# A change to a kernel

A Trainium2 kernel in raw Bass. Each change is traced through the code before it is run; then its result is given, and at the end why.

## The inputs

From the reference program:

~~~python
kernel_name = 'mk_adaln_d1_jaxref_r4_91c680'
~~~

The reference program's inputs, by name, type and shape:

~~~text
L0_attn_x: float32 [16, 512, 256]
L0_attn_Wq: float32 [512, 256]
L0_attn_Wkv_down: float32 [64, 256]
L0_attn_Wk_up: float32 [512, 64]
L0_attn_Wv_up: float32 [512, 64]
L0_attn_Wo: float32 [256, 512]
L0_ffn_Wr: float32 [256, 8]
L0_ffn_br: float32 [8]
L0_ffn_W1: float32 [8, 256, 1024]
L0_ffn_b1: float32 [8, 1024]
L0_ffn_W2: float32 [8, 1024, 256]
L0_ffn_b2: float32 [8, 256]
L0_ffn_gamma: float32 [256]
L0_ffn_beta: float32 [256]
L0_ffn_token_mask: int32 [4, 512]
L0_c: float32 [16, 256]
L0_wmod: float32 [256, 1536]
~~~

## The kernel

This version passes the check below. Parts that the changes do not touch are left out, as marked.

~~~python
import math
from contextlib import ExitStack
import concourse.bass as bass
from concourse import mybir
F32, F32R, F16 = mybir.dt.float32, mybir.dt.float32r, mybir.dt.float16
U32, I32 = mybir.dt.uint32, mybir.dt.int32
ALU, ACT, AX = mybir.AluOpType, mybir.ActivationFunctionType, mybir.AxisListType
P = 128
NB, T, D = 16, 512, 256
H, R = 8, 64
KC = D // P
TC = T // P
NT = NB * T
NCH = NT // P
E, F = 8, 1024
CAP = -(-NT * 5 // (E * 4))
BLK = 256
SPARES = BLK
EPS = 1e-5
UNITS = H * TC
BIG = 127 * P
NDIG, HALF_BITS, BASE, BY_DVE = 10, 15, 8, 4
EARLY = NB - 2
QUART = NT // 4
NBLV = CAP // BLK
def weight(d):
    return float(BASE ** (NDIG // 2 - 1 - d % (NDIG // 2)) << (HALF_BITS if d < NDIG // 2 else 0))
class Stream:
    def __init__(self, sem, per, step, base):
        self.sem, self.per, self.step, self.base = sem, per, step, base
    def done(self, ins):
        ins.then_inc(self.sem, self.step)
    def wait(self, eng, b, k):
        value = b * (self.per * self.step) + (k + 1) * self.step + self.base
        if not isinstance(value, int) or value > self.base:
            eng.wait_ge(self.sem, value)
def start(eng, streams):
    for stream in streams:
        if stream.base:
            eng.sem_inc(stream.sem, stream.base)
def snap(eng, x):
    return x if isinstance(x, int) else eng.snap(x)
class PairStream:
    def __init__(self, sem, parity):
        self.sem, self.parity = sem, parity
    def done(self, ins):
        ins.then_inc(self.sem, 16)
    def wait(self, eng, b):
        eng.wait_ge(self.sem, b * 8 + (16 - 8 * self.parity))
class TopTwo:
    STEPS, EXP_FROM, EXP_TO = 20, 7, 12
    def __init__(self, m, batches, wide, small, s_dd, s_exp):
        self.b, self.n = batches, batches.stop - batches.start
        self.logits = m["LOGITS"][:, :, batches, :]
        self.eq, self.oh1, self.oh2, self.l2 = (x.rearrange("p (q b e) -> p q b e", q=TC, e=E) for x in wide)
        self.m1, self.m2, self.i1, self.i2, self.ex, self.w1, self.w2, self.den = (x.rearrange("p (q b) -> p q b", q=TC) for x in small)
        self.rank = m["RANK8"][:, :].unsqueeze(1).unsqueeze(1).broadcast_to([P, TC, self.n, E])
        self.s_dd, self.s_exp = s_dd, s_exp
    def each(self, x):
        return x.unsqueeze(3).broadcast_to([P, TC, self.n, E])
    def exponential(self, act):
        act.wait_ge(self.s_dd, 1)
        act.activation(self.ex, self.den, ACT.Exp).then_inc(self.s_exp, 1)
    def step(self, dve, k, link):
        L, eq, oh1, oh2, l2 = self.logits, self.eq, self.oh1, self.oh2, self.l2
# ... lines 66 to 79 left out
        elif k == 7:
            link(dve.tensor_tensor(self.den, self.m2, self.m1, ALU.subtract))
            dve.sem_inc(self.s_dd, 1)
        elif k == 8:
# ... lines 84 to 90 left out
        elif k == 12:
            dve.wait_ge(self.s_exp, 1)
            link(dve.tensor_scalar(self.den, self.ex, 1.0, None, ALU.add))
        elif k == 13:
            link(dve.reciprocal(self.w1, self.den))
        elif k == 14:
            link(dve.tensor_tensor(self.w2, self.ex, self.w1, ALU.mult))
# ... lines 98 to 108 left out
    def __init__(self, eng, sem):
        self.eng, self.sem, self.n = eng, sem, 0
    def __call__(self, ins):
        ins.then_inc(self.sem, 1)
        self.n += 1
        self.eng.wait_ge(self.sem, self.n)
def hi_lo_matmul(eng, out, lhs, rhs, first=True, last=True):
    eng.matmul(out, lhs[0], rhs[0], start=first, stop=False)
    eng.matmul(out, lhs[0], rhs[1], start=False, stop=False)
    return eng.matmul(out, lhs[1], rhs[0], start=False, stop=last)
def build_program(nc, ap, out):
    top = ExitStack()
    with top:
        def sb(name, shape, dt=F32, ctx=top):
            return ctx.enter_context(nc.sbuf_tensor(name, shape, dt))
        def sem(name, ctx=top):
            return ctx.enter_context(nc.semaphore(name))
        PS = top.enter_context(nc.psum_tensor("PS", [P, 8, 512], F32))
        h2_dram = nc.dram_tensor("h2_rows", [NT + SPARES, D + E], F32).ap()
        acc_dram = nc.dram_tensor("acc_rows", [NT + SPARES, D], F32).ap()
        mod_dram = nc.dram_tensor("mod_rows", [NB, 5, D], F32).ap()
# ... lines 130 to 139 left out
            def sba(name, shape, dt=F32):
                return sb(name, shape, dt, attn)
# ... lines 142 to 147 left out
                    ("SA", [P, KC, NB], F32), ("CA1", [P, KC, NB], F32),
                    ("K2", [P, 2, T], F32R), ("Q2", [P, H, T], F32R),
                    ("V1", [P, 2, TC, R], F32), ("ONE", [P, R], F32)):
                m[k] = sba(k, shape, dt)
            m["s_xin"] = [PairStream(sem(f"xin{j}"), j) for j in range(2)]
            attention(nc, ap, m, sem, sba)
        m["GBG"], m["s_gbg"] = sb("GBG", [P, NB, D]), sem("tgbg")
        m["INFO"], m["GATEp"] = sb("INFO", [1, 3 * E + 2], I32), sb("GATEp", [P, 7])
        m["s_w1"], m["s_w2"], m["s_b"] = Stream(sem("fw1"), 1, 16, 0), Stream(sem("fw2"), 1, 16, 0), sem("fb")
        with nc.Block() as block:
            with ExitStack() as kept:
                def sbk(name, shape, dt=F32):
                    return sb(name, shape, dt, kept)
                m["IDX"] = sbk("IDX", [P, E * CAP // P], U32)
                m["W1F"], m["W2F"] = sbk("W1F", [P, KC, F]), sbk("W2F", [P, F // P, D])
                m["B1R"], m["B2"] = sbk("B1R", [E * F // P, P]), sbk("B2", [P, E, D])
                expert_tiles(m, sem, sbk)
                with ExitStack() as tiles, nc.allow_low_precision(reason="counts of at most 512 are exact in 16 bits"):
                    route(nc, ap, m, sem, lambda name, shape, dt=F32: sb(name, shape, dt, tiles), block)
                with ExitStack() as tiles:
                    experts(nc, ap, m, sem, lambda name, shape, dt=F32: sb(name, shape, dt, tiles), block)
            with ExitStack() as tiles:
                last_norm(nc, out, m, sem, lambda name, shape, dt=F32: sb(name, shape, dt, tiles), block)
def attention(nc, ap, m, sem, sb):
    PS, IDENT, X1, LOGITS = m["PS"], m["IDENT"], m["X1"], m["LOGITS"]
    AH, AL, DH, DL, GH, GL, WR, BR = (m[k] for k in ("AH", "AL", "DH", "DL", "GH", "GL", "WR", "BR"))
    x_rows = ap["L0_attn_x"].rearrange("b (c p) n -> p (b c) n", p=P)
    NHI, NLO = sb("NHI", [P, KC, T], F32R), sb("NLO", [P, KC, T], F32R)
    MODB = sb("MODB", [P, 4, D])
    K1, K2 = sb("K1", [P, 2, T], F32R), m["K2"]
    V1, ONE = m["V1"], m["ONE"]
    Q1, Q2 = sb("Q1", [P, H, T], F32R), m["Q2"]
    NMAX, MROW = sb("NMAX", [P, 2, 2 * TC]), sb("MROW", [2 * TC, P], F32R)
    PF, SF = sb("PF", [P, 2 * TC, T]), sb("SF", [P, 2, 2, T])
    SPAN = (NB - 4) * TC * D
    def late(offset, *shape, rows=P):
        size = math.prod(shape)
        assert offset + size <= SPAN
        flat = X1[0:rows, 4 * TC:NCH, :].rearrange("p c n -> p (c n)")[:, offset:offset + size]
        if len(shape) == 2:
            return flat.rearrange("p (j n) -> p j n", j=shape[0])
        return flat
    WQ, WK, WD = late(0, H, D, rows=R), late(2048, H, R, rows=R), late(2560, D, rows=R)
    C, SG, ST = late(2816, D, rows=NB), late(3072, D, rows=NB), late(3328, KC, NB)
    DIFF, DIFM = late(3360, P).bitcast(I32), late(3488, P).bitcast(I32)
    WM, WO, WV = late(3616, KC, 6 * D), late(6688, KC, H * R), late(7712, H // 2, R)
    WOT, GB, MR = late(8224, H // 2, D), late(9248, 2, D, rows=NB), late(9760, 5, D, rows=NB)
    MA = late(11040, 2, D, rows=NB)
    SIGN, COUNT, MID2 = late(11680, BASE), late(11688, BASE), late(11696, 2, BASE)
    ECOLI = late(11712, 1).bitcast(I32)
    ZERO = MODB[:, :, :].rearrange("p j n -> p (j n)")[:, 0:D + E]
    silu_ps = PS[:, 0, 0:KC * NB].rearrange("p (k b) -> p k b", k=KC)
    modt_ps = PS[:, 1, 0:4 * NB].rearrange("p (j b) -> p j b", j=4)
    wdt_ps = PS[:, 2, 0:KC * R].rearrange("p (k r) -> p k r", k=KC)
    def pair_ps(j):
        return PS[:, 3 * (j // 2), (j % 2) * D:(j % 2 + 1) * D]
    s_c, s_wmt, s_wa, s_wm, s_wo, s_gb, s_wr = (sem(x) for x in ("s_c", "s_wmt", "s_wa", "s_wm", "s_wo", "s_gb", "s_wr"))
    s_id, s_zero, s_const, s_keypad, s_pad, s_diff, s_mask = (sem(x) for x in ("s_id", "s_zero", "s_const", "s_keypad", "s_pad", "s_diff", "s_mask"))
    s_rc = sem("s_rc")
    s_pset, s_aset, s_dset, s_mr, s_out = (sem(x) for x in ("s_pset", "s_aset", "s_dset", "s_mr", "s_setout"))
    SILU_T, MODT, WDT, A_DONE, WOT_T, G_DONE, MODS = range(1, 8)
    SILU, DH_DONE, AH_DONE, WOT_DONE, GH_DONE, RAW_DONE = 1, 3, 5, 7, 9, 13
    ST_DONE, SA_DONE, DL_DONE, AL_DONE, GL_DONE = 1, 3, 5, 7, 9
    XF, RDEN = sb("XF", [P, T]), sb("RDEN", [P, T // 32])
    XH, XL = sb("XH", [P, H // 2, T], F32R), sb("XL", [P, H // 2, T], F32R)
    XN1, H2 = sb("XN1", [P, TC, D]), sb("H2", [P, TC, D])
    LTF = sb("LTF", [P, T])
    YT = sb("YT", [P, 2, D])
    NF, H2T = sb("NF", [P, KC, T]), sb("H2T", [P, TC, KC, P])
    GATE = sb("GATE", [P, 16])
    NS6, MV = sb("NS6", [P, 2 * TC, 6]), sb("MV", [P, 2 * TC, 2])
    NV, NY, NTMP, NB1 = (sb(x, [P, 2 * TC]) for x in ("NV", "NY", "NTMP", "NB1"))
    EPSC, HALF, ONE5, NEG1 = (m[x] for x in ("EPSC", "HALF", "ONE5", "NEG1"))
    n4, n1 = TC * EARLY * E, TC * EARLY
    flat = [x[:, :, :].rearrange("p k n -> p (k n)") for x in (NF, XN1)]
    s_top = sem("s_top")
    early = TopTwo(m, slice(0, EARLY), [x[:, j * n4:(j + 1) * n4] for x in flat for j in range(2)],
                   [LTF[:, j * n1:(j + 1) * n1] for j in range(8)], sem("s_topd"), sem("s_tope"))
    TOP_AT, TOP_EXP = [(NB - 1, 12 + k) for k in range(20)], (NB - 1, 21)
    streams = []
    def S(name, per, step=1, base=1):
        streams.append(Stream(sem(name), per, step, base))
        return streams[-1]
    s_st, s_mx = S("st", UNITS), S("mx", UNITS)
    s_pv, s_den, s_sum = S("pv", TC * (H // 2)), S("den", H // 2), S("sum", (TC - 1) * H)
    s_mt, s_q, s_proj, s_n1t, s_lat, s_vt, s_h2t, s_lg = (
        S("mt", H // 2), S("q", 4), S("proj", TC), S("n1t", KC), S("lat", 1), S("vt", 1), S("h2t", TC), S("lg", 1))
    s_exp, s_qhi, s_latc, s_v, s_nf = S("exp", UNITS), S("qhi", 16), S("latc", 3), S("vv", 1), S("nf", KC)
    s_xn1, s_xn2, s_h2c, s_xhi, s_mrow = S("xn1", TC), S("xn2", TC), S("h2c", TC), S("xhi", H // 2), S("mrow", H // 2)
    s_mred, s_x, s_qlo, s_nhi, s_klo = S("mred", UNITS), S("x", 4 * (H // 2)), S("qlo", 8), S("nhi", KC), S("klo", 1)
    s_y, s_x1, s_lgc = S("y", TC), S("x1", TC), S("lgc", 1)
    s_xlo = S("xlo", H // 2)
    NORM_OPS = 9
    s_stat = [S("stat1", 2 * TC), S("stat2", 2 * TC)]
    s_norm = S("norm", NORM_OPS)
    FINAL_OPS = 6
    s_fnorm = [sem(f"fnorm{j}") for j in range(2)]
    s_hmul, s_hadd, s_gbb, s_nlo = S("hmul", TC), S("hadd", TC), S("gbb", TC), S("nlo", KC)
    s_xin = m["s_xin"]
    s_modin = [PairStream(sem(f"modin{j}"), j) for j in range(2)]
    s_mdma, m["s_h2out"] = S("mdma", H // 2, 16), S("h2out", 2, 16)
    s_h2out = m["s_h2out"]
    def st_bank(n):
        return PS[:, n % 2, :]
    def mx_bank(n):
        return PS[:, 2 + n % 2, :]
    def num_bank(p):
        return PS[:, 4 + p % 2, :]
    def split(u):
        return u // (2 * TC), u % 2, u % (2 * TC) // 2
    def values_read(eng, b, u):
        p, odd, c = split(u)
        s_pv.wait(eng, b, TC * p + c)
        s_sum.wait(eng, b, 2 * (TC - 1) * p + 2 * max(c - 1, 0) + odd)
    def due(slots, b, n):
        return [(c, b - at // UNITS) for c, at in enumerate(slots) if at % UNITS == n and exists(b - at // UNITS)]
    def scale_of(b):
        return b + 2
    AHEAD, PV_AT, ADD_LAG, DIV_AT, XH_AT, NORM_AT, MOD_AT, OUT_AT = 13, 4, 2, 12, 16, 19, 41, 63
    STAT_AT, XN1_AT, XN2_AT, H2_AT, GBB_AT = (2, 6, 6, 9), (2, 2, 4, 5), (50, 51, 52, 53), (52, 55, 57, 59), (58, 62, 71, 72)
    AT = {("mrow", 1): 4, ("mrow", 2): 12, ("mrow", 3): 20, ("mrow", 0): -4, ("den", 0): 12, ("den", 1): 20, ("den", 2): 28,
          ("den", 3): 36, ("q", 0): -17, ("q", 1): -10, ("q", 2): -2, ("q", 3): 6, ("n1t", 0): -23, ("n1t", 1): -22,
          ("lat", 0): -18, ("vt", 0): -15, ("proj", 0): 42, ("proj", 1): 45, ("proj", 2): 47, ("proj", 3): 48, ("h2t", 0): 58,
          ("h2t", 1): 58, ("h2t", 2): 61, ("h2t", 3): 64, ("lg", 0): 66}
    JOBS = {n: [(kind, idx, -(at // UNITS)) for (kind, idx), at in AT.items() if at % UNITS == n] for n in range(UNITS)}
    ORDER = [j for n in range(UNITS) for j in JOBS.get(n, [])]
    LAG = {"mrow": 0, "proj": 1, "q": 3, "n1t": 1, "lat": 0, "vt": 1, "lg": 2, "h2t": 2, "den": 0}
    banks, free = {}, [-1, -1]
    for job in ORDER:
        n = AT[job[0], job[1]] % UNITS
        banks[job] = min((0, 1), key=lambda x: free[x])
        free[banks[job]] = n + LAG[job[0]] + 1
    ACTS = {"q": [((0,), 0), ((1,), 0)], "mrow": [((0,), 0)], "lat": [((0,), 0)], "vt": [((0,), 1)], "n1t": [((0,), 0)], "h2t": [((0,), 0)]}
    FREED = {"mrow": (s_mrow, 1, 0), "proj": (s_y, 1, 0), "q": (s_qlo, 2, 1), "n1t": (s_nf, 1, 0), "lat": (s_klo, 1, 0),
             "vt": (s_v, 1, 0), "h2t": (s_h2c, 1, 0), "lg": (s_lgc, 1, 0), "den": (s_x, 4, 0)}
    DENS = {job[1]: job for job in ORDER if job[0] == "den"}
    def at_slot(job):
        return next(n for n, jobs in JOBS.items() if job in jobs)
    def exists(b):
        return not isinstance(b, int) or 0 <= b < NB
    def job_bank(job):
        return PS[:, 6 + banks[job], :]
    def final(b):
        return isinstance(b, int) and b == NB - 1
    final_den, FINAL_PROJ = mx_bank(0), (0, 1, 3, 4)
    s_hmul2, s_hadd2 = sem("hmul2"), sem("hadd2")
    def proj_bank(b, job):
        return PS[:, FINAL_PROJ[job[1]], :] if final(b) else job_bank(job)
    def wait_job_bank(eng, b, job):
        at = ORDER.index(job) - 1
        while True:
            kind, idx, off = ORDER[at % len(ORDER)]
            bb = b + at // len(ORDER) + off
            if isinstance(bb, int) and bb < 0 and at < -len(ORDER):
                return
            if banks[kind, idx, off] == banks[job] and exists(bb):
                stream, each, last = FREED[kind]
                stream.wait(eng, bb, idx * each + last)
                return
            at -= 1
    def unit(b, n):
        return b + n // UNITS, n % UNITS
    def batches(eng, body, first=3, looped=NB - 6):
        only = bass.OrderedEngineSet([eng.engine])
        for b in range(-2, first):
            body(b, b % 2)
        with nc.Fori(0, looped // 2, engines=only, hint_back_edge=True) as i:
            for j in range(2):
                body(i * 2 + (first + j), (first + j) % 2)
        for b in range(first + looped, NB + 2):
            body(b, b % 2)
    with nc.Block() as block:
        @block.sync
        def _(sp):
            def load_x(b, par, row):
                sp.dma_start(X1[:, bass.ds(row, TC), :], x_rows[:, bass.ds(row, TC), :]
                             ).then_inc(s_xin[par].sem, 16)
            sp.dma_start(C, ap["L0_c"]).then_inc(s_c, 16)
            m["s_xin"][0].done(sp.dma_start(X1[:, 0:TC, :], x_rows[:, 0:TC, :]))
            wmod = ap["L0_wmod"].rearrange("(k p) n -> p k n", p=P)
            sp.dma_start(WM[:, :, 0:2 * D], wmod[:, :, 0:2 * D]).then_inc(s_wmt, 16)
            sp.dma_start(WD, ap["L0_attn_Wkv_down"]).then_inc(s_wa, 16)
            sp.dma_start(WQ, ap["L0_attn_Wq"].rearrange("(h d) n -> d h n", h=H)).then_inc(s_wa, 16)
            sp.dma_start(WK, ap["L0_attn_Wk_up"].rearrange("(h d) n -> d h n", h=H)).then_inc(s_wa, 16)
            sp.dma_start(WO, ap["L0_attn_Wo"].rearrange("(k p) n -> p k n", p=P)).then_inc(s_wo, 16)
            sp.dma_start(WV, ap["L0_attn_Wv_up"].rearrange("(j p) n -> p j n", p=P)).then_inc(s_wo, 16)
            sp.dma_start(WM[:, :, 2 * D:6 * D], wmod[:, :, 2 * D:6 * D]).then_inc(s_wm, 16)
            m["s_xin"][1].done(sp.dma_start(X1[:, TC:2 * TC, :], x_rows[:, TC:2 * TC, :]))
            for j, name in enumerate(("L0_ffn_gamma", "L0_ffn_beta")):
                sp.dma_start(GB[:, j, :], ap[name].partition_broadcast(NB)).then_inc(s_gb, 16)
            sp.dma_start(WR[:, :, :], ap["L0_ffn_Wr"].rearrange("(k p) n -> p k n", p=P)).then_inc(s_wr, 16)
            sp.dma_start(BR[:, :], ap["L0_ffn_br"].partition_broadcast(P)).then_inc(s_wr, 16)
            sp.wait_ge(s_zero, 1)
            for row in range(NT, NT + SPARES, P):
                sp.dma_start(m["h2_dram"][row:row + P, :], ZERO).then_inc(s_out, 16)
                sp.dma_start(m["acc_dram"][row:row + P, :], ZERO[:, 0:D]).then_inc(s_out, 16)
            def body(b, par):
                if not (isinstance(b, int) and b == -2) and exists(b + 3):
                    row = snap(sp, (b + 3) * TC)
                    s_stat[0].wait(sp, b + 1, 2 * TC - 1)
                    load_x(b + 3, 1 - par, row)
                for n in range(UNITS):
                    at = (b, n) if isinstance(b, int) else None
                    if at == (-1, 29):
                        sp.wait_ge(s_pad, 1)
                    if at == (0, 22):
                        sp.wait_ge(s_mr, 1)
                        sp.dma_start(m["mod_dram"], MR).then_inc(s_out, 16)
                    if at == (1, MOD_AT % UNITS):
                        sp.wait_ge(s_out, 16 + 32 * (SPARES // P))
                    if n % 8 == 5:
                        tb, p = unit(b, n + 3)
                        p = p // 8
                        if exists(tb):
                            s_mrow.wait(sp, tb, p)
                            s_mdma.done(sp.dma_start(Q2[R:R + 1, 2 * p:2 * p + 2, :].rearrange("r h n -> r (h n)").bitcast(F32),
                                                     MROW[:, :].bitcast(F32)))
                    for _, pb in due((MOD_AT,), b, n):
                        row = snap(sp, pb)
                        s_gbb.wait(sp, pb - 1, TC - 1)
                        sp.dma_start(MODB[:, :, :], m["mod_dram"][bass.ds(row, 1), 0:4, :].rearrange("a j n -> (a j) n").partition_broadcast(P)
                                     ).then_inc(s_modin[(par - MOD_AT // UNITS) % 2].sem, 16)
            batches(sp, body)
        @block.gpsimd
        def _(pool):
            pool.memset(IDENT[:, :], 0.0).then_inc(s_id, 1)
            pool.wait_ge(s_id, 1)
            pool.affine_select(out=IDENT[:, :], in_=IDENT[:, :], compare_op=ALU.not_equal, fill=1.0, base=0,
                               pattern=[[-1, P]], channel_multiplier=1).then_inc(s_id, 1)
            start(pool, streams)
            for name, value in (("EPSC", EPS), ("HALF", -0.5), ("ONE5", 1.5), ("NEG1", -1.0)):
                pool.memset(m[name][:, :], value).then_inc(s_const, 1)
            pool.memset(ONE[:, :], 1.0).then_inc(s_const, 1)
            pool.memset(ZERO, 0.0).then_inc(s_zero, 1)
            pool.iota(DIFF, pattern=[[1, P]], base=P, channel_multiplier=-1).then_inc(s_diff, 1)
            pool.wait_ge(s_const, 5)
            pool.wait_ge(s_zero, 1)
            pool.wait_ge(s_diff, 1)
            def norm_scale(b):
                new, old = exists(b + 2), exists(b - 1)
                if not (new or old):
                    return
                if final(b - 1):
                    for j in range(2):
                        cols = slice(TC + 2 * j, TC + 2 * j + 2)
                        s_stat[1].wait(pool, b - 1, TC * j + TC - 1)
                        if j == 0:
                            s_xn2.wait(pool, b - 2, TC - 1)
                        pool.tensor_tensor(NV[:, cols], MV[:, cols, 1], EPSC[:, cols], ALU.add).then_inc(s_fnorm[j], 1)
                        pool.wait_ge(s_fnorm[j], 1)
                        pool.tensor_tensor(NY[:, cols], NV[:, cols], HALF[:, cols], ALU.pow).then_inc(s_fnorm[j], 1)
                    return
                cols, k, st = slice(0 if new else TC, 2 * TC if old else TC), scale_of(b), s_norm
# ... lines 401 to 428 left out
            def add_up(b, u):
                p, odd, c = split(u)
                if c == 0 or final(b) and p == H // 2 - 1:
                    return
                total, tile = SF[:, p % 2, odd, :], PF[:, u % 8, :]
                s_exp.wait(pool, b, u)
                if c == 1:
                    s_den.wait(pool, b, p - 2)
                    s_sum.done(pool.tensor_tensor(total, PF[:, u % 8 - 2, :], tile, ALU.add))
                else:
                    s_sum.wait(pool, b, 2 * (TC - 1) * p + 2 * (c - 2) + odd)
                    s_sum.done(pool.tensor_tensor(total, total, tile, ALU.add))
            def routing_constants():
                n = [0]
                def link(ins):
                    ins.then_inc(s_rc, 1)
                    n[0] += 1
                    pool.wait_ge(s_rc, n[0])
                f32 = dict(allow_small_or_imprecise_dtypes=True)
                RANK8, IOT, SPARE, TOK1, NEED, NBLEV = (m[x] for x in ("RANK8", "IOT", "SPARE", "TOK1", "NEED", "NBLEV"))
                LEVEL, STEP, MOVE = (m[x] for x in ("LEVEL", "STEP", "MOVE"))
# ... lines 450 to 482 left out
            def body(b, par):
                for n in range(UNITS):
# ... lines 485 to 493 left out
                    if n == NORM_AT:
                        norm_scale(b)
                    for job in [x for x in ORDER if x[0] == "n1t" and (at_slot(x) + LAG["n1t"]) % UNITS == n]:
                        idx, jb = job[1], b + job[2]
                        if exists(jb):
# ... lines 499 to 519 left out
            def add_beta(pb, c):
                x = X1[:, bass.ds(pb * TC + c, 1), :].rearrange("p c n -> p (c n)")
                s_gbb.done(pool.tensor_tensor(x, x, MODB[:, 3, :], ALU.add))
# ... lines 523 to 527 left out
        def _(act):
# ... lines 529 to 534 left out
            def body(b, par):
                for n in range(UNITS):
# ... lines 537 to 559 left out
                    if exists(tb):
                        s_st.wait(act, tb, u)
                        values_read(act, tb, u - 8)
                        s_exp.done(act.activation(PF[:, u % 8, :], st_bank(u), ACT.Exp))
                    for job, odds in [(job, odds) for job in ORDER for odds, lag in ACTS.get(job[0], ()) if (at_slot(job) + lag) % UNITS == n]:
                        kind, idx, off = job
                        off -= (at_slot(job) + ACTS[kind][odds[0]][1]) // UNITS
                        jb = b + off
                        if not exists(jb):
                            continue
                        bank = job_bank(job)
                        jp = (par + off) % 2
                        if kind == "mrow":
                            s_mt.wait(act, jb, idx)
                            s_mdma.wait(act, jb, idx - 1)
                            s_mrow.done(act.activation(MROW[:, :], bank[0:2 * TC, 0:P], ACT.Copy))
                        elif kind == "q":
                            s_q.wait(act, jb, idx)
                            s_st.wait(act, jb - 1, 8 * idx + 7)
                            for odd in odds:
                                for half in range(2):
                                    s_qhi.done(act.activation(Q1[half * R:(half + 1) * R, 2 * idx + odd, :],
                                                              bank[odd * R:(odd + 1) * R, :], ACT.Copy))
                        elif kind == "lat":
                            s_lat.wait(act, jb, 0)
                            s_st.wait(act, jb - 2, UNITS - 1)
# ... lines 586 to 589 left out
                            s_latc.done(act.activation(K2[0:R, jp, :], K1[0:R, jp, :].bitcast(F32), ACT.Copy))
                        elif kind == "vt":
                            s_vt.wait(act, jb, 0)
                            s_pv.wait(act, jb - 2, TC * (H // 2) - 1)
                            s_v.done(act.activation(V1[:, jp, :, :],
                                                      bank.rearrange("p (c r) -> p c r", c=TC)[:, :, 0:R], ACT.Copy))
                        elif kind == "n1t":
                            s_n1t.wait(act, jb, idx)
                            s_nlo.wait(act, jb - 1, idx)
                            s_nf.done(act.activation(NF[:, idx, :], bank, ACT.Identity,
                                                     bias=m["SA"][:, idx, bass.ds(jb, 1)], scale=m["CA1"][:, idx, bass.ds(jb, 1)]))
                        elif kind == "h2t":
                            s_h2t.wait(act, jb, idx)
                            s_lg.wait(act, jb - 1, 0)
# ... lines 604 to 636 left out
        def _(dve):
            def gate(which, c):
                dve.memset(GATE[:, which * 8 + c:which * 8 + c + 1], 0.0)
# ... lines 640 to 656 left out
            def final_scale(j):
                cols, done = slice(TC + 2 * j, TC + 2 * j + 2), s_fnorm[j]
                v, y, t, nmr, mean = NV[:, cols], NY[:, cols], NTMP[:, cols], NB1[:, cols], MV[:, cols, 0]
                dve.wait_ge(done, 2)
                dve.tensor_tensor(t, y, y, ALU.mult).then_inc(done, 1)
                dve.wait_ge(done, 3)
                dve.scalar_tensor_tensor(out=t, in0=t, scalar=-0.5, in1=v, op0=ALU.mult, op1=ALU.mult).then_inc(done, 1)
                dve.wait_ge(done, 4)
                dve.scalar_tensor_tensor(out=y, in0=t, scalar=1.5, in1=y, op0=ALU.add, op1=ALU.mult).then_inc(done, 1)
                dve.wait_ge(done, 5)
                dve.scalar_tensor_tensor(out=nmr, in0=mean, scalar=-1.0, in1=y, op0=ALU.mult, op1=ALU.mult).then_inc(done, 1)
            def normalise(b, n, place):
# ... lines 669 to 672 left out
                if (part, place) == (0, 1):
                    s_den.wait(dve, xb, p)
                    s_xhi.wait(dve, xb, p - 1)
                    s_xlo.wait(dve, xb, p - 1)
                    den = final_den if final(xb) and p == H // 2 - 1 else job_bank(DENS[p])
                    s_x.done(dve.transpose(XF[:, :], den))
                elif (part, place) == (1, 0):
                    s_x.wait(dve, xb, 4 * p)
# ... lines 681 to 688 left out
            def finish(b, n):
                p = H // 2 - 1
                if n + UNITS == XH_AT + 8 * p + 1:
                    s_xhi.wait(dve, b, p)
                    s_proj.wait(dve, b - 1, TC - 1)
                    s_xlo.done(dve.tensor_tensor(XL[:, p, :], XF[:, :], XH[:, p, :].bitcast(F32), ALU.subtract))
                for c in range(1, TC, 2):
                    if n + UNITS == H2_AT[c]:
                        s_xn2.wait(dve, b, c)
                        dve.tensor_tensor(H2[:, c, :], H2[:, c, :], MODB[:, 1, :], ALU.mult).then_inc(s_hmul2, 1)
                        dve.wait_ge(s_hmul2, c // 2 + 1)
                        dve.tensor_tensor(H2[:, c, :], H2[:, c, :], MODB[:, 2, :], ALU.add).then_inc(s_hadd2, 1)
# ... lines 701 to 705 left out
            def low_keys():
                dve.wait_ge(s_aset, DH_DONE)
                for j in range(2):
                    chain(dve.tensor_tensor(DL[:, :, j * R:(j + 1) * R], wdt_ps, DH[:, :, j * R:(j + 1) * R].bitcast(F32), ALU.subtract))
            def low_queries():
                dve.wait_ge(s_aset, AH_DONE)
                for k in range(KC):
                    chain(dve.scalar_tensor_tensor(out=AL[:, k, :], in0=PS[:, 4 + k, :], scalar=float(R) ** -0.5,
                                                   in1=AH[:, k, :].bitcast(F32), op0=ALU.mult, op1=ALU.subtract))
            def low_outputs():
                dve.wait_ge(s_aset, GH_DONE)
                for j in range(2):
                    chain(dve.tensor_tensor(GL[:, 2 * j:2 * j + 2, :], PS[:, 3 * j, :].rearrange("p (j n) -> p j n", j=2),
                                            GH[:, 2 * j:2 * j + 2, :].bitcast(F32), ALU.subtract))
            def gate_sign(j):
                sign, g = MA[:, j, :], MR[:, 4 * j, :]
                chain(dve.tensor_scalar(sign, g, 0.0, 2.0, ALU.is_ge, ALU.mult))
                chain(dve.tensor_scalar(sign, sign, -1.0, None, ALU.add))
            def gate_size(j):
                sign, g = MA[:, j, :], MR[:, 4 * j, :]
                chain(dve.tensor_tensor(g, g, sign, ALU.mult))
                chain(dve.scalar_tensor_tensor(out=g, in0=g, scalar=0.25, in1=sign, op0=ALU.max, op1=ALU.mult))
            def last_rows():
                chain(dve.tensor_tensor(MR[:, 3, :], MR[:, 4, :], GB[:, 1, :], ALU.mult))
                dve.tensor_tensor(MR[:, 4, :], MR[:, 4, :], GB[:, 0, :], ALU.mult).then_inc(s_mr, 1)
            def same_expert():
                dve.wait_ge(s_diff, 1)
                mask(dve.tensor_scalar(DIFM, DIFF, E - 1, None, ALU.bitwise_and))
                mask(dve.tensor_scalar(m["SAME"][:, :], DIFM, 0.0, None, ALU.is_equal))
                mask(dve.scalar_tensor_tensor(out=m["LOWER"][:, :], in0=DIFF, scalar=float(P), in1=m["SAME"][:, :],
                                              op0=ALU.is_gt, op1=ALU.mult))
                dve.wait_ge(s_rc, 2)
                mask(dve.tensor_scalar(ECOLI, ECOLI, E - 1, None, ALU.bitwise_and))
                mask(dve.tensor_scalar(m["ECOL"][:, :], ECOLI, float(CAP), float(-1 - BIG), ALU.mult, ALU.add))
            def body(b, par):
                pb, pp, nb = b - 1, 1 - par, b + 2
                for n in range(UNITS):
# ... lines 743 to 780 left out
                    for job in [x for x in ORDER if (at_slot(x) + LAG[x[0]]) % UNITS == n]:
# ... lines 782 to 787 left out
                        if kind == "q":
                            for odd in range(2):
                                s_qhi.wait(dve, jb, 4 * idx + 2 * odd + 1)
                                h = 2 * idx + odd
                                s_qlo.done(dve.tensor_tensor(Q2[0:R, h, :], bank[odd * R:(odd + 1) * R, :],
                                                             Q1[odd * R:(odd + 1) * R, h, :].bitcast(F32), ALU.subtract))
                        elif kind == "proj":
                            s_modin[jp].wait(dve, jb)
                            s_proj.wait(dve, jb, idx)
# ... lines 797 to 803 left out
                            if final(jb) and idx == TC - 1:
                                for j in range(2):
                                    final_scale(j)
                        elif kind == "n1t":
                            s_nf.wait(dve, jb, idx)
                            s_q.wait(dve, jb - 1, 3)
                            s_nhi.done(dve.tensor_copy(NHI[:, idx, :], NF[:, idx, :]))
                        elif kind == "lat":
                            s_latc.wait(dve, jb, 1)
                            s_klo.done(dve.tensor_tensor(K1[R:P, jp, :], bank[R:P, :], K1[0:R, jp, :].bitcast(F32), ALU.subtract))
                        elif kind == "lg":
                            s_lg.wait(dve, jb, idx)
                            s_lgc.done(dve.tensor_tensor(
# ... lines 817 to 832 left out
        def _(pe):
            def project(b, job, pairs):
                rows = slice(job[1] * P, (job[1] + 1) * P)
                for p in pairs:
                    last = hi_lo_matmul(pe, proj_bank(b, job)[:, 0:D], (XH[:, p, rows], XL[:, p, rows]),
                                        (GH[:, p, :], GL[:, p, :]), p == 0, p == H // 2 - 1)
                return last
# ... lines 840 to 858 left out
            def modulation(j):
                for k in range(KC):
                    last = pe.matmul(PS[0:NB, 1 - j, :], ST[:, k, :], WM[:, k, 2 * (j + 1) * D:2 * (j + 2) * D],
                                     start=(k == 0), stop=(k == KC - 1))
                return last
            def output_rows():
                pe.wait_ge(s_wo, 32)
                pe.wait_ge(s_dset, SA_DONE)
                for j in range(H // 2):
                    for k in range(KC):
                        last = pe.transpose(pair_ps(j)[:, k * P:(k + 1) * P], WO[:, k, j * P:(j + 1) * P], IDENT[:, :])
                last.then_inc(s_pset, 1)
            def value_outputs():
                pe.wait_ge(s_aset, WOT_DONE)
                for j in range(H // 2):
                    for odd in range(2):
                        rows = slice(odd * R, (odd + 1) * R)
                        last = pe.matmul(pair_ps(j)[rows, :], WV[rows, j, :], WOT[rows, j, :], start=True, stop=True)
                last.then_inc(s_pset, 1)
            def body(b, par):
                for n in range(UNITS):
# ... lines 880 to 897 left out
                    if at == (1, 0):
                        pe.wait_ge(s_wr, 32)
                    if final(b - 1) and n == AT["den", 3] % UNITS:
                        s_xhi.wait(pe, b - 1, 2)
                        s_xlo.wait(pe, b - 1, 2)
                        s_x.wait(pe, b - 1, 4 * 2 + 3)
                        s_exp.wait(pe, b - 1, UNITS - 1)
                        for job in [x for x in ORDER if x[0] == "proj"]:
                            project(b - 1, job, range(H // 2 - 1))
                    tb, u = unit(b, n + 1)
# ... lines 908 to 926 left out
                    for job in JOBS.get(n, []):
                        kind, idx, off = job
                        jb = b + off
                        if not exists(jb) or kind == "den":
                            continue
                        wait_job_bank(pe, b, job)
                        bank = job_bank(job)
                        jp = (par + off) % 2
                        if kind == "mrow":
                            s_mred.wait(pe, jb, 8 * idx + 7)
                            s_mt.done(pe.transpose(bank[0:2 * TC, 0:P], NMAX[:, idx % 2, :], IDENT[:, :]))
                        elif kind == "q":
# ... lines 939 to 944 left out
                            s_q.done(last)
                        elif kind == "lat":
                            s_nhi.wait(pe, jb, KC - 1)
                            s_nlo.wait(pe, jb, KC - 1)
# ... lines 949 to 951 left out
                            s_lat.done(last)
                        elif kind == "vt":
                            s_latc.wait(pe, jb, 2)
                            for c in range(TC):
                                last = pe.transpose(bank[:, c * P:(c + 1) * P], LTF[:, c * P:(c + 1) * P], IDENT[:, :])
                            s_vt.done(last)
                        elif kind == "n1t":
                            s_xn1.wait(pe, jb, TC - 1)
                            for c in range(TC):
                                last = pe.transpose(bank[:, c * P:(c + 1) * P], XN1[:, c, idx * P:(idx + 1) * P], IDENT[:, :])
                            s_n1t.done(last)
                        elif kind == "proj":
                            s_xhi.wait(pe, jb, 3)
                            s_xlo.wait(pe, jb, 3)
                            s_proj.done(project(jb, job, range(H // 2 - 1 if final(jb) else 0, H // 2)))
                        elif kind == "h2t":
                            if final(jb) and idx % 2:
                                pe.wait_ge(s_hadd2, idx // 2 + 1)
# ... lines 970 to 973 left out
                            s_h2t.done(last)
                        elif kind == "lg":
                            if not final(jb):
                                s_h2c.wait(pe, jb, TC - 1)
# ... lines 978 to 984 left out
                    if n % 4 == PV_AT % 4:
# ... lines 986 to 1006 left out
                        for job in JOBS.get(n, []):
                            kind, p, off = job
                            if kind == "den" and exists(b + off) and not (final(b + off) and p == H // 2 - 1):
                                wait_job_bank(pe, b, job)
                                for odd in range(2):
# ... lines 1012 to 1016 left out
def weight_rows(ap):
    return (ap["L0_ffn_W1"].rearrange("e (k p) f -> p (e k) f", p=P),
            ap["L0_ffn_W2"].rearrange("e (f p) n -> p (e f) n", p=P))
def route(nc, ap, m, sem, sb, block):
    PS, IDENT, LOGITS = m["PS"], m["IDENT"], m["LOGITS"]
    NS = NCH // TC
    SLOTC = E * CAP // P
    RING = 8
    STEPS = 2 * NCH // RING
    FAR = 4.0 * NT
    BUSY = 16
# ... lines 1028 to 1030 left out
    HI, LO, LOW, SGN, EQT, RANK, SEL, SCAN, DST, ZT = (
        sb(x, [P, T]) for x in ("HI", "LO", "LOW", "SGN", "EQT", "RANK", "SEL", "SCAN", "DST", "ZT"))
    SAME, LOWER, ONES, BEFORE = m["SAME"], m["LOWER"], sb("ONES", [P, P]), sb("BEFORE", [P, P])
    RANK8, IOT, SPARE, TOK1, ECOL, PIDX, LOW8 = (m[x] for x in ("RANK8", "IOT", "SPARE", "TOK1", "ECOL", "PIDX", "LOW8"))
    LEVEL, STEP, MOVE, NEED, NBLEV = (m[x] for x in ("LEVEL", "STEP", "MOVE", "NEED", "NBLEV"))
    CAND, CNTS, NEXTC = sb("CAND", [P, 2, BASE]), sb("CNTS", [P, BASE - 1], F16), sb("NEXTC", [P, BASE])
    PASS, DIG = sb("PASS", [P, BASE - 1]), sb("DIG", [P, 1])
    CNT, EXACT = sb("CNT", [P, 8]), sb("EXACT", [P, 4], F16)
    D12 = sb("D12", [P, 2, NCH])
    DI, AI, BI = (sb(x, [P, 2, NCH], U32) for x in ("DI", "AI", "BI"))
    AF, BF = sb("AF", [P, 2, NCH], F16), sb("BF", [P, 2, NCH], F16)
    with ExitStack() as digits:
        BITS = digits.enter_context(nc.sbuf_tensor("BITS", [P, 2, T], U32))
        JUNK = [digits.enter_context(nc.sbuf_tensor(f"JUNK{j}", [P, T], F32)) for j in range(BASE - 1)]
    RINGS = 3
    OB, OE, OA = (sb(x, [P, RINGS, w, RING], F16) for x, w in (("OB", P), ("OE", SLOTC), ("OA", SLOTC)))
    NUMB, TOK16 = sb("NUMB", [P, P, RING], F16), sb("TOK16", [P, 2 * NCH], F16)
    sb("SPACE", [P, T + 64])
    ZP = sb("ZP", [P, P], F16)
    LW, LP, LBASE = sb("LW", [P, 2, SLOTC]), sb("LP", [P, 2, SLOTC]), sb("LBASE", [P, 2, SLOTC])
    TOTAL, OVER, PRIOR, FIRSTB, BLOCKS, LASTB = (
        sb(x, [P, w]) for x, w in (("TOTAL", 1), ("OVER", NBLV), ("PRIOR", NBLV), ("FIRSTB", 1), ("BLOCKS", 1), ("LASTB", 1)))
    ASG = sb("ASG", [P, 2], F16)[:, 0:1]
    JUNKB, PICK, TABLE = sb("JUNKB", [P, NBLV]), sb("PICK", [P, E]), sb("TABLE", [P, 3 * E + 2])
# ... lines 1055 to 1059 left out
    ZEROS, BEFORE_AT, POOL_CONSTS = 3, 5, 7
# ... lines 1061 to 1069 left out
    def by_expert(x):
        return x.unsqueeze(2).broadcast_to([P, NCH, E])
# ... lines 1072 to 1105 left out
        def blocks(d):
            if d == 1:
                act.wait_ge(s_nbt, 1)
                act.activation(TOTAL[:, :], asg_ps, ACT.Copy).then_inc(s_nba, 1)
            if d == 2:
                act.wait_ge(s_nbt, 2)
                act.activation(PRIOR[:, :], prior_ps, ACT.Copy, accum_out=FIRSTB[:, :]).then_inc(s_nba, 1)
                act.activation(JUNKB[:, :], OVER[:, :], ACT.Copy, accum_out=BLOCKS[:, :]).then_inc(s_nba, 1)
# ... lines 1114 to 1194 left out
        def link(ins):
            ins.then_inc(s_dve, 1)
            n[0] += 1
            dve.wait_ge(s_dve, n[0])
# ... lines 1199 to 1261 left out
        def to_integers(j):
            link(dve.tensor_scalar(DI[:, j, :], D12[:, j, :], float(BIG), None, ALU.add))
        def to_places(j):
            dve.tensor_scalar(AI[:, j, :], DI[:, j, :], 7, None, ALU.logical_shift_right).then_inc(s_dv, 1)
            dve.tensor_scalar(BI[:, j, :], DI[:, j, :], P - 1, None, ALU.bitwise_and).then_inc(s_dv, 1)
        def to_floats(j):
            dve.wait_ge(s_dv, 4 * j + 2)
            dve.tensor_copy(AF[:, j, :], AI[:, j, :]).then_inc(s_dv, 1)
            dve.tensor_copy(BF[:, j, :], BI[:, j, :]).then_inc(s_dv, 1)
            dve.wait_ge(s_dv, 4 * j + 4)
# ... lines 1272 to 1310 left out
def expert_tiles(m, sem, sb):
    streams = []
    def S(name, per, step=1, base=1):
        streams.append(Stream(sem(name), per, step, base))
        return streams[-1]
    FC, BT = F // P, BLK // P
# ... lines 1317 to 1331 left out
def half_of_inner(j):
    return slice(j * (F // 2), (j + 1) * (F // 2))
def high_weights_1(act, m, a):
    m["s_w1"].wait(act, a, 0)
    for j in range(2):
        cols = half_of_inner(j)
        m["xs"]["w1h"].done(act.activation(m["W1H"][:, :, cols], m["W1F"][:, :, cols], ACT.Copy))
def high_weights_2(act, m, a):
    m["s_w2"].wait(act, a, 0)
    m["xs"]["w2h"].done(act.activation(m["W2H"][:, :, :], m["W2F"][:, :, :], ACT.Copy))
def low_weights_1(dve, m, a, j):
    cols = half_of_inner(j)
    m["xs"]["w1h"].wait(dve, a, j)
    m["xs"]["w1l"].done(dve.tensor_tensor(m["W1L"][:, :, cols], m["W1F"][:, :, cols], m["W1H"][:, :, cols].bitcast(F32), ALU.subtract))
def scatter(pool, m):
    for t in range(BLK // P):
        off = bass.IndirectOffsetOnAxis(ap=m["TOKS"][:, t:t + 1], axis=0)
        m["xs"]["sc"].done(pool.indirect_dma_start(out=m["acc_dram"], out_offset=off, in_=m["YS"][:, t, :], in_offset=None,
                                                   compute_op=ALU.add))
def first_scatter(pool, m):
    start(pool, m["xstreams"])
    s_init = m["s_init"]
    for k in ("TOKP", "TOKG", "TOKS", "TOKN"):
        pool.iota(m[k][:, :].bitcast(I32), pattern=[[P, BLK // P]], base=NT, channel_multiplier=1).then_inc(s_init, 1)
    pool.memset(m["YS"][:, :, :], 0.0).then_inc(s_init, 1)
    pool.memset(m["GATEp"][:, :], 0.0).then_inc(s_init, 1)
    pool.memset(m["NOUGHT"][:, :], 0).then_inc(s_init, 1)
    pool.wait_ge(s_init, 7)
    scatter(pool, m)
def experts(nc, ap, m, sem, sb, block):
    PS, IDENT, IDX, INFO = m["PS"], m["IDENT"], m["IDX"], m["INFO"]
    FC, BT = F // P, BLK // P
    MAXB, LEAD = CAP // BLK, 3
    GATES_USED = 6
# ... lines 1366 to 1369 left out
    XG = sb("XG", [P, BT, D + E])
    TOKN, TOKG, TOKP, TOKS, NOUGHT, YS, GATE = (m[x] for x in ("TOKN", "TOKG", "TOKP", "TOKS", "NOUGHT", "YS", "GATEp"))
    XTH, XTL = sb("XTH", [P, KC, BLK], F32R), sb("XTL", [P, KC, BLK], F32R)
    HF, HH, HL = sb("HF", [P, 4, BLK]), sb("HH", [P, 4, BLK], F32R), sb("HL", [P, 4, BLK], F32R)
    YB, GATES, NEXT = sb("YB", [P, BT, D]), sb("GATES", [P, BT]), sb("NEXT", [P, BT])
    HELD = sb("HELD", [P, 1])
# ... lines 1376 to 1382 left out
    def h_bank(f):
        return PS[:, 1 + f % 4, 0:BLK]
    def y_bank(t):
        return PS[:, 5 + t, 0:D]
    def actives(eng):
        return eng.value_load(INFO[0:1, 3 * E:3 * E + 1], min_val=1, max_val=E)
    def each(eng, first, middle, last):
        with eng.Fori(0, actives(eng)) as a:
            e = eng.value_load(INFO[0:1, bass.ds(a, 1)], min_val=0, max_val=E - 1)
            more = eng.value_load(INFO[0:1, bass.ds(a + E, 1)], min_val=1, max_val=MAXB - 1)
            g0 = eng.value_load(INFO[0:1, bass.ds(a + 2 * E, 1)], min_val=0, max_val=E * MAXB)
            if first is not None:
                first(e, a, g0)
            with eng.Fori(0, more) as k:
                middle(e, a, g0 + k, k)
            last(e, a, g0 + more, more)
    @block.sync
    def _(sp):
        w1, w2 = weight_rows(ap)
        nact = actives(sp)
        sp.wait_ge(s_gx.sem, 2 * 16 * BT)
        with sp.Fori(0, nact) as a:
            e = sp.value_load(INFO[0:1, bass.ds(a + 1, 1)], min_val=0, max_val=E - 1)
            k_row, f_row = sp.snap(e * KC), sp.snap(e * FC)
            s_w1l.wait(sp, a, 1)
            s_w1.done(sp.dma_start(W1F[:, :, :], w1[:, bass.ds(k_row, KC), :]))
            s_w2l.wait(sp, a, 0)
            s_w2.done(sp.dma_start(W2F[:, :, :], w2[:, bass.ds(f_row, FC), :]))
    @block.gpsimd
    def _(pool):
        def gate(j):
            return pool.tensor_tensor(GATE[:, j:j + 1], GATE[:, GATES_USED:], GATE[:, GATES_USED:], ALU.add)
        def shift(g):
            s_sc.wait(pool, g, BT - 1)
            s_tok.done(pool.tensor_tensor(TOKS[:, :], TOKP[:, :], NOUGHT[:, :], ALU.add))
            s_tok.wait(pool, g, 1)
            s_tok.done(pool.tensor_tensor(TOKP[:, :], TOKG[:, :], NOUGHT[:, :], ALU.add))
            s_tok.wait(pool, g, 2)
            s_tok.done(pool.tensor_tensor(TOKG[:, :], TOKN[:, :], NOUGHT[:, :], ALU.add))
            s_tok.wait(pool, g, 3)
# ... lines 1423 to 1453 left out
        def block(e, a, g, k):
            act.activation(DUMMY[:, 1:2], IDENT[:, 0:1], ACT.Gelu)
            for f in range(FC):
                s_m1.wait(act, g, f)
                s_hl.wait(act, g, f - 4)
                s_gelu.done(act.activation(HF[:, f % 4, :], h_bank(f), ACT.Gelu, bias=B1[:, bass.ds(e * FC + f, 1)]))
# ... lines 1460 to 1462 left out
        def last(e, a, g, k):
            block(e, a, g, k)
            high_weights_1(act, m, a + 1)
            s_m2.wait(act, g, FC - 1)
            act.activation(DUMMY[:, 0:1], IDENT[:, 0:1], ACT.Copy)
            high_weights_2(act, m, a + 1)
# ... lines 1469 to 1471 left out
        def split_tokens(g):
            s_t.wait(dve, g, 0)
            s_m1.wait(dve, g, -1)
            for c in range(KC):
                s_xh.done(dve.tensor_copy(XTH[:, c, :], xt[:, c, :]))
                s_xh.wait(dve, g, c)
                s_xl.done(dve.tensor_tensor(XTL[:, c, :], xt[:, c, :], XTH[:, c, :].bitcast(F32), ALU.subtract))
        def next_gates(e, g):
            s_gx.wait(dve, g, 0)
            s_gcopy.wait(dve, g, -1)
            dve.memset(HELD[:, :], 0.0)
            s_gate.done(dve.tensor_copy(NEXT[:, :].unsqueeze(2), XG[:, :, bass.ds(e + D, 1)]))
        def expert(e, a, g):
            next_gates(e, g)
            split_tokens(g)
            low_weights_1(dve, m, a, 1)
            s_w2h.wait(dve, a, 0)
            s_w2l.done(dve.tensor_tensor(W2L[:, :, :], W2F[:, :, :], W2H[:, :, :].bitcast(F32), ALU.subtract))
# ... lines 1490 to 1520 left out
        def transposes(g):
            s_gx.wait(pe, g, 0)
            s_xl.wait(pe, g, -1)
            for c in range(KC):
                for t in range(BT):
                    last = pe.transpose(xt_bank[:, c * BLK + t * P:c * BLK + (t + 1) * P], XG[:, t, c * P:(c + 1) * P], IDENT[:, :])
            s_t.done(last)
        def mm1(g, f):
            s_gelu.wait(pe, g, f - 4)
            cols = slice(f * P, (f + 1) * P)
            for c in range(KC):
                if f == 0:
                    s_xl.wait(pe, g, c)
                last = hi_lo_matmul(pe, h_bank(f), (W1H[:, c, cols], W1L[:, c, cols]),
                                    (XTH[:, c, :], XTL[:, c, :]), c == 0, c == KC - 1)
            s_m1.done(last)
        def mm2(a, g, f):
            if f == 0:
                s_w2l.wait(pe, a, 0)
                s_y.wait(pe, g, -1)
            s_hl.wait(pe, g, f)
            for t in range(BT):
                rows = slice(t * P, (t + 1) * P)
                last = hi_lo_matmul(pe, y_bank(t), (HH[:, f % 4, rows], HL[:, f % 4, rows]),
                                    (W2H[:, f, :], W2L[:, f, :]), f == 0, f == FC - 1)
            s_m2.done(last)
        def expert(e, a, g):
            transposes(g)
            s_w1l.wait(pe, a, 0)
            for f in range(LEAD):
                mm1(g, f)
# ... lines 1552 to 1568 left out
def last_norm(nc, out, m, sem, sb, block):
    X1, PS, GBG, s_gbg = m["X1"], m["PS"], m["GBG"], m["s_gbg"]
    GROUPS = (2, 4, 4, 4, 2)
    FIRST = [sum(GROUPS[:j]) * TC for j in range(len(GROUPS) + 1)]
    STEPS, VAR_DONE, PAIRS, BANKS = 13, 8, NCH // 2, 7
    A = sb("A", [P, NCH, D])
    S6 = sb("S6", [P, NCH, 6])
    VAR, DEL, Y, NMR = (sb(x, [P, NCH]) for x in ("VAR", "DELt", "Yr", "NMR"))
    TMP, ODD, DEL2, SUM, Y2 = (PS[:, BANKS, j * NCH:(j + 1) * NCH] for j in range(5))
    GATE, ROOT = sb("GATEt", [P, NB]), sb("ROOTt", [P, NCH])
# ... lines 1579 to 1582 left out
    def batch(tile, b):
        return tile[:, b * TC:(b + 1) * TC, :]
    def pair_bank(q):
        return PS[:, q % BANKS, :]
# ... lines 1587 to 1602 left out
        def stats(c):
            if c < TC:
                dve.wait_ge(s_first[c], 16)
            if c % TC == 0:
                if c:
                    dve.wait_ge(s_in[c // TC], 16)
                dve.memset(GATE[:, c // TC:c // TC + 1], 0.0).then_inc(s_gate, 1)
            dve.bn_stats(S6[:, c, :], A[:, c, :]).then_inc(s_stat, 1)
# ... lines 1611 to 1614 left out
            def made(i):
                dve.wait_ge(s_step, STEPS * j + i + 1)
# ... lines 1617 to 1653 left out
        def scale(q):
            dve.wait_ge(s_xn, 2 * q + 2)
            dve.tensor_tensor(A[:, 2 * q:2 * q + 2, :], pair_bank(q).rearrange("p (c n) -> p c n", c=2),
                              GBG[:, 2 * q // TC:2 * q // TC + 1, :].broadcast_to([P, 2, D]), ALU.mult).then_inc(s_mul, 1)
# ... lines 1658 to 1681 left out
        def root(j):
            cols = slice(FIRST[j], FIRST[j + 1])
            act.wait_ge(s_step, STEPS * j + VAR_DONE)
            act.activation(ROOT[:, cols], VAR[:, cols], ACT.Sqrt).then_inc(s_root, 1)
# ... lines 1686 to 1696 left out
    def _(pool):
        for q in range(PAIRS):
            pool.wait_ge(s_mul, q + 1)
            x = X1[:, 2 * q:2 * q + 2, :]
            pool.tensor_tensor(x, x, A[:, 2 * q:2 * q + 2, :], ALU.add).then_inc(s_add, 1)
def kernel(**inputs):
# ... lines 1703 to 1707 left out
    for name, value in inputs.items():
        arrays[f"in_{name}"] = np.ascontiguousarray(value)
        aps[name] = nc.dram_tensor(f"in_{name}", arrays[f"in_{name}"].shape, mybir.dt.from_np(arrays[f"in_{name}"].dtype),
                                   kind="ExternalInput").ap()
    out = nc.dram_tensor("out_x", (NB, T, D), F32, kind="ExternalOutput").ap()
# ... lines 1713 to 1715 left out
~~~

## The check

Each version is built for the chip and then run in the instruction-level simulator with its race detector on. The run must end, and the outputs must be finite and agree with the reference within bounds. A version can fail by a data race, a semaphore race, a deadlock, NaN or inf, wrong values, a read of memory that it has not written, or a refusal by the build. The simulator fills memory that was never written with NaN and refuses most reads of bytes that still belong to an earlier tile.

## Change 1, to the kernel above

~~~diff
--- before.py
+++ after.py
@@ -265,10 +265,8 @@
         return b + 2
     AHEAD, PV_AT, ADD_LAG, DIV_AT, XH_AT, NORM_AT, MOD_AT, OUT_AT = 13, 4, 2, 12, 16, 19, 41, 63
     STAT_AT, XN1_AT, XN2_AT, H2_AT, GBB_AT = (2, 6, 6, 9), (2, 2, 4, 5), (50, 51, 52, 53), (52, 55, 57, 59), (58, 62, 71, 72)
-    AT = {("mrow", 1): 4, ("mrow", 2): 12, ("mrow", 3): 20, ("mrow", 0): -4, ("den", 0): 12, ("den", 1): 20, ("den", 2): 28,
-          ("den", 3): 36, ("q", 0): -17, ("q", 1): -10, ("q", 2): -2, ("q", 3): 6, ("n1t", 0): -23, ("n1t", 1): -22,
-          ("lat", 0): -18, ("vt", 0): -15, ("proj", 0): 42, ("proj", 1): 45, ("proj", 2): 47, ("proj", 3): 48, ("h2t", 0): 58,
-          ("h2t", 1): 58, ("h2t", 2): 61, ("h2t", 3): 64, ("lg", 0): 66}
+    AT = {("mrow", 1): 4, ("mrow", 2): 12, ("mrow", 3): 20, ("mrow", 0): -4, ("q", 0): -17, ("q", 1): -10, ("q", 2): -2, ("q", 3): 6, ("n1t", 0): -24, ("n1t", 1): -24,
+          ("lat", 0): -18, ("proj", 0): 42, ("proj", 1): 45, ("proj", 2): 47, ("proj", 3): 48, ("vt", 0): -16, ("h2t", 0): 60, ("h2t", 1): 60, ("h2t", 2): 64, ("h2t", 3): 64, ("lg", 0): 68, ("den", 0): 12, ("den", 1): 20, ("den", 2): 28, ("den", 3): 36}
     JOBS = {n: [(kind, idx, -(at // UNITS)) for (kind, idx), at in AT.items() if at % UNITS == n] for n in range(UNITS)}
     ORDER = [j for n in range(UNITS) for j in JOBS.get(n, [])]
     LAG = {"mrow": 0, "proj": 1, "q": 3, "n1t": 1, "lat": 0, "vt": 1, "lg": 2, "h2t": 2, "den": 0}
@@ -277,7 +275,7 @@
         n = AT[job[0], job[1]] % UNITS
         banks[job] = min((0, 1), key=lambda x: free[x])
         free[banks[job]] = n + LAG[job[0]] + 1
-    ACTS = {"q": [((0,), 0), ((1,), 0)], "mrow": [((0,), 0)], "lat": [((0,), 0)], "vt": [((0,), 1)], "n1t": [((0,), 0)], "h2t": [((0,), 0)]}
+    ACTS = {"q": [((0,), 0), ((1,), 0)], "mrow": [((0,), 0)], "lat": [((0,), 0)], "vt": [((0,), 0)], "n1t": [((0,), 0)], "h2t": [((0,), 0)]}
     FREED = {"mrow": (s_mrow, 1, 0), "proj": (s_y, 1, 0), "q": (s_qlo, 2, 1), "n1t": (s_nf, 1, 0), "lat": (s_klo, 1, 0),
              "vt": (s_v, 1, 0), "h2t": (s_h2c, 1, 0), "lg": (s_lgc, 1, 0), "den": (s_x, 4, 0)}
     DENS = {job[1]: job for job in ORDER if job[0] == "den"}
~~~

### Trace

1. The hunks.
- `AT`: `n1t` moves -23/-22 → -24/-24, `vt` -15 → -16, `h2t` 58/58/61/64 → 60/60/64/64, `lg` 66 → 68. `den` goes to the end of the dict, `vt` after `proj`. `JOBS`, `ORDER` and the derived `banks` (PSUM banks 6 and 7) change.
- `ACTS["vt"]`: lag 1 → 0, so the scalar engine handles `vt` in its own slot.

2. Slots modulo `UNITS` = 32, in the new `ORDER`: 0: h2t2, h2t3; 4: mrow1, lg, den3; 6: q3; 8: n1t0, n1t1; 10: proj0; 12: mrow2, den0; 13: proj1; 14: lat; 15: q0, proj2; 16: proj3, vt; 20: mrow3, den1; 22: q1; 28: mrow0, h2t0, h2t1, den2; 30: q2.

3. Bank run, `free=[-1,-1]`, ties to 0: h2t2 b0, h2t3 b1, mrow1 b0, lg b1, den3 b0, q3 b0 (free 10), n1t0 b1 (10), n1t1 b0, proj0 b0, mrow2 b1, den0 b0, proj1 b0, lat b1, q0 b0 (19), proj2 b1 (17), proj3 b1 (18), vt b1, mrow3 b1, den1 b0, q1 b0, mrow0 b1, h2t0 b0, h2t1 b1, den2 b0 (29), q2 b0 (34).

4. Does any job take a bank unguarded? `wait_job_bank` walks `ORDER` back to the previous job on that bank and waits on its `FREED` stream. PE issues non-den jobs first, den afterwards; in slots 4, 12, 20 and 28 den is last in `ORDER`, so walk and issue agree. No bank race follows.

5. Do the data of moved jobs exist? `h2t` is later than `H2_AT` (52 to 59). `n1t` at slot 8 waits `s_xn1.wait(pe, jb, TC - 1)`, and `XN1_AT` ends at 5. `vt` waits `s_latc` index 2 from slot 14. `lg` for batch 13 falls at b=15 slot 4, its vector part at slot 6, before `TOP_AT` starts at 12. For batch 15 it is b=17 slot 4, inside `NB + 2`. These hold.

6. Which releases now come later than the waiting slot? The vector engine handles a job at slot + `LAG`. Before, the tightest releases were in the same slot: proj3 at 16 awaited proj2 at 15+1, and vt at 17 awaited proj3 at 16+1. After the change:
- n1t1 at 8 (b0) awaits q3, vector slot 6+3 = 9.
- vt at 16 (b1) awaits proj3, vector slot 16+1 = 17.
- h2t2 at 0 (b0) awaits q2, vector slot 30+3 = 33, slot 1 of that trip.
PE must stop in slot n until the vector engine reaches its job in slot n+1. den releases only need `s_x` at 4p (the transpose), so proj1 at 13 is unaffected.

7. Does the scalar engine stop too? Its `ACTS` lags are 0 for all three: in slot 8 it waits `s_n1t`, in slot 16 `s_vt` (formerly slot 18), in slot 0 `s_h2t`. The Trainium skill, on the PSUM page, calls the scalar and vector queues strict FIFO, so nothing behind those waits proceeds.

8. Does the vector engine need something behind those waits? `finish` shows low halves at `XH_AT + 8 * p + 1`, waiting `s_xhi.wait(dve, b, p)`. `XH_AT` is 16, so if every pair follows that rule the low halves fall at slots 17, 25, 33 (=1) and 41 (=9): three of them are exactly the slots in step 6. The matching `XH` would then be produced in slots 16, 0 and 8, where the scalar engine stands. The lines that produce `XH` (604 to 636 or 537 to 559) and the remaining pairs' low halves are left out.

9. Is the cycle certain? If `XH` follows the job loop in the scalar body, and the low half precedes the job loop in the vector body, the ring closes: scalar waits vt, vt waits `s_y`, `s_y` sits behind the low half, which waits `s_xhi`. If `XH` comes first, it opens. `exp` does precede the job loop, so that side does not block.

10. A second possible ring: the maxima. mx runs `AHEAD` = 13 ahead; if the vector engine reduces in the same slot as PE issues mx, vector slot 9 needs PE slot 9, while PE stands in 8. Those lines are left out (908 to 926, 817 to 832).

11. Weighing: bank ordering and data are covered by `wait_job_bank` and the job waits, so races and wrong values are unlikely. The margin lost is one slot in three places, coinciding with the `XH` hand-over. The forecast is a hang, unproved because the placement of `XH` and the reductions is hidden; if it passes, the riskiest access is vt on bank 7, closed by `s_y`.

Verdict before the run: it deadlocks (chance of passing: 45 in 100).

### Result

The version passed the check.

## Why change 1 passed

A near version deadlocked:

~~~text
DeadlockException: Deadlock detected!
simulate(): machine quiescent with 7 timeline(s) still parked — deadlock:
  Core 0: PE waits for DVE, DVE waits for PE.
  The program has branches, so an instruction said to be still to come may never run.
  Core 0: PE is stuck at I-7369 (EventSemaphore, just before kernel.py:973): x (Sem149) is 25 and must be >= 26. DVE I-4796 (StreamTranspose, kernel.py:678) would add 1, but comes 1 instruction after I-4795, where DVE is stuck; 103 more instructions would add to it.
[cut]
~~~

From that version to this one:

~~~diff
--- before.py
+++ after.py
@@ -266,8 +266,6 @@
     AHEAD, PV_AT, ADD_LAG, DIV_AT, XH_AT, NORM_AT, MOD_AT, OUT_AT = 13, 4, 2, 12, 16, 19, 41, 63
     STAT_AT, XN1_AT, XN2_AT, H2_AT, GBB_AT = (2, 6, 6, 9), (2, 2, 4, 5), (50, 51, 52, 53), (52, 55, 57, 59), (58, 62, 71, 72)
-    AT = {("mrow", 1): 4, ("mrow", 2): 12, ("mrow", 3): 20, ("mrow", 0): -4, ("den", 0): 12, ("den", 1): 20, ("den", 2): 28,
-          ("den", 3): 36, ("q", 0): -17, ("q", 1): -10, ("q", 2): -2, ("q", 3): 6, ("n1t", 0): -23, ("n1t", 1): -22,
-          ("lat", 0): -18, ("vt", 0): -15, ("proj", 0): 42, ("proj", 1): 45, ("proj", 2): 47, ("proj", 3): 48, ("h2t", 0): 60,
-          ("h2t", 1): 60, ("h2t", 2): 64, ("h2t", 3): 64, ("lg", 0): 66}
+    AT = {("mrow", 1): 4, ("mrow", 2): 12, ("mrow", 3): 20, ("mrow", 0): -4, ("q", 0): -17, ("q", 1): -10, ("q", 2): -2, ("q", 3): 6, ("n1t", 0): -24, ("n1t", 1): -24,
+          ("lat", 0): -18, ("proj", 0): 42, ("proj", 1): 45, ("proj", 2): 47, ("proj", 3): 48, ("vt", 0): -16, ("h2t", 0): 60, ("h2t", 1): 60, ("h2t", 2): 64, ("h2t", 3): 64, ("lg", 0): 68, ("den", 0): 12, ("den", 1): 20, ("den", 2): 28, ("den", 3): 36}
     JOBS = {n: [(kind, idx, -(at // UNITS)) for (kind, idx), at in AT.items() if at % UNITS == n] for n in range(UNITS)}
     ORDER = [j for n in range(UNITS) for j in JOBS.get(n, [])]
@@ -278,5 +276,5 @@
         banks[job] = min((0, 1), key=lambda x: free[x])
         free[banks[job]] = n + LAG[job[0]] + 1
-    ACTS = {"q": [((0,), 0), ((1,), 0)], "mrow": [((0,), 0)], "lat": [((0,), 0)], "vt": [((0,), 1)], "n1t": [((0,), 0)], "h2t": [((0,), 0)]}
+    ACTS = {"q": [((0,), 0), ((1,), 0)], "mrow": [((0,), 0)], "lat": [((0,), 0)], "vt": [((0,), 0)], "n1t": [((0,), 0)], "h2t": [((0,), 0)]}
     FREED = {"mrow": (s_mrow, 1, 0), "proj": (s_y, 1, 0), "q": (s_qlo, 2, 1), "n1t": (s_nf, 1, 0), "lat": (s_klo, 1, 0),
              "vt": (s_v, 1, 0), "h2t": (s_h2c, 1, 0), "lg": (s_lgc, 1, 0), "den": (s_x, 4, 0)}
~~~

The risky place is slot 28, where `den` 2 and `h2t` 0 and 1 now meet. PE issues its slot's jobs in two loops: the first skips den (`kind == "den": continue`), and a later loop issues it. `wait_job_bank` instead walks `ORDER`, which follows the order of the `AT` dict. The rule, from the code, is that within a slot den must stand behind the other jobs on its bank in `ORDER`.

The near version listed den before `h2t`, so slot 28 read mrow0, den2, h2t0, h2t1. Its bank run gives den2 index 0 (`free` 29), and h2t0, on a tie, index 0 too. At b = 1, the first trip on which this `h2t` exists, h2t0 therefore waits on `s_x` for index 2 * 4 of batch 1: 16 + 9 + 1 = 26. The message shows 25 against 26. The missing `StreamTranspose` needs den2, which PE issues only after h2t0; that the vector engine is parked at the `s_den` wait is likely.

Here den ends the dict, so slot 28 reads mrow0, h2t0, h2t1, den2. The walk from h2t0 reaches q1, already issued. Slot 4, where `lg` now joins den3, is ordered in the same way, but there the two take different banks, so the walk from `lg` does not meet den3. In the starting kernel `h2t` 0 and 1 sat in slot 26 and `lg` in slot 2; den shared slots only with an earlier `mrow`.

On a chip. No chip run of this version is shown, and a pass in the simulator leaves that open.

The trace in hindsight. Steps 6 to 9 misled the forecast. Step 6, "PE must stop in slot n until the vector engine reaches its job in slot n+1", is a fair count, but such a stop is only a stall unless the vector engine needs something PE has not yet issued. Step 9 left that open ("If `XH` comes first, it opens"), and step 11 still ranked a hang first. The pass shows that neither this ring nor the one in step 10 closes.

Step 4 had already reached the decisive fact, "den is last in `ORDER`, so walk and issue agree", but treated it as routine. The printed code showed more: the diff moves den to the end of the dict exactly when `h2t` enters slot 28 and `lg` enters slot 4. Trying the old dict order with the new slots would have given h2t0 the bank of den2 and the impossible wait, which explains the reordering as the cure for a hang. The bank run in step 3 recounts correctly.

To carry over. When jobs move into a slot shared with a kind that is issued in a separate later loop, check that the list used to find a bank's previous owner puts that kind last in the slot. A wait on a release one slot later is a hang only if a full ring can be quoted.
